# A change to a kernel

A Trainium2 kernel in raw Bass for eight cores. Each change is traced through the code before it is run; then its result is given, and at the end why.

## The inputs

From the reference program:

~~~python
kernel_name = 'mk_flamingo_gated_d1_seqx_r4_ea8c8d'
~~~

The reference program's inputs, by name, type and shape, before any split over the cores:

~~~text
x: float32 [8, 256, 1024]
ctx_4096: float32 [8, 256, 1024]
g_xattn: float32 [1]
g_ffn: float32 [1]
L0_ffn_rmsnorm_weight: float32 [1024]
L0_ffn_Wg: float32 [2752, 1024]
L0_ffn_Wu: float32 [2752, 1024]
L0_ffn_Wd: float32 [1024, 2752]
~~~

## The kernel

This version passes the check below. Parts that the changes do not touch are left out, as marked.

~~~python
import math
from contextlib import ExitStack
import concourse.bass as bass
from concourse import mybir
from concourse.alu_op_type import AluOpType as ALU
F32 = mybir.dt.float32
BF16 = mybir.dt.bfloat16
F16 = mybir.dt.float16
ACT = mybir.ActivationFunctionType
AX_X = mybir.AxisListType.X
CORES = 8
P = 128
B, L, D, I = 8, 2 * P, 1024, 2752
HALF = D // 2
HEADS = HALF // P
NT = L // P
NK = D // P
NI = -(-I // P)
LAST = I - (NI - 1) * P
# ... lines 20 to 24 left out
TAKEN = -3.0e38
LN_EPS = 1e-5
RMS_EPS = 1e-6
# ... lines 28 to 34 stand in the diff
ROW_PAIRS = 8
GS_SLOTS = 3
WORK_BANKS = 4
# ... lines 38 to 41 left out
C_INV = 6 * P
C_AGG = C_INV + 4 * P
C_SUM = C_AGG + 4 * P
C_IDENT = C_SUM + P
C_END = C_IDENT + P
def dft_constants():
# ... lines 48 to 50 left out
    for eo in range(2):
# ... lines 52 to 58 left out
        u[P - 1] += m[P:].sum(axis=0)
# ... lines 60 to 73 left out
        for kind, (m, a) in enumerate(((inv_plain, inv_plain), (inv_corr, inv_agg))):
# ... lines 75 to 87 left out
    return [(a, min(a + NK, NI)) for a in range(0, NI, NK)]
Q_AFTER = 9
RMS_LOAD = 9
# ... lines 91 to 106 stand in the diff
        TRANSPOSED += [("q", t) for t in range(NT)]
    for _t in range(NT):
        if _u == H_AFTER[_t]:
            TRANSPOSED += [("h%d" % _t, n) for n in range(len(HIDDEN_TILES))]
    TRANSPOSED += [(_u, n) for n in range(len(tiles_of(_u)))]
# ... lines 112 to 128 stand in the diff
def work_use(*name):
    at = WORK.index(name)
    return at % WORK_BANKS, sum(WORK[n] is not None for n in range(at % WORK_BANKS, at, WORK_BANKS))
def transposed_before(u, n):
    return TRANSPOSED.index((u, n))
def split(u):
    return I if u < UNITS - 1 else LAST_SPLIT
def rounded_before(u):
    return 2 * u if u < NI else 2 * NI - 1 + u - NI
def products_before(n):
    return n + sum(1 for _, p in STEPS[:n] if p == PAIRS - 1)
def program(nc, io, out):
    ctx = ExitStack()
    with ctx:
# ... lines 143 to 147 left out
        xl = sb("xl", [P, NT, D])
        raw = sb("raw", [P, WD_SLOTS * I])
# ... lines 150 to 152 left out
        ws = sb("ws", [P, 32, 2])
        rw = sb("rw", [P, UNITS, 2])
        gs_2 = sb("gs_2", [P, 4 * P])
        hmax = sb("hmax", [P, NT, len(GROUPS)])
# ... lines 157 to 159 left out
        bn = sb("bn", [P, 2, NT, 2, 6])
# ... lines 161 to 167 left out
        veps, rstd, nmr, veps2, rstd2, rr2, ms, ms2, r2, a, amx, smax, s, rs, sc = col[:15]
        hm, s_127, s2, rs2, s2g, sc2 = col[15:21]
        mv = cols[:, 48:52].rearrange("p (t k) -> p t k", t=NT)
        mv2 = cols[:, 52:56].rearrange("p (t k) -> p t k", t=NT)
        REGION = 24 * D + P // 2
        region = sb("region", [P, REGION])
        taken = [0]
        def part(n):
            taken[0] += n
            assert taken[0] <= REGION
            return region[:, taken[0] - n:taken[0]]
# ... lines 179 to 184 left out
        ck = part(2 * D).rearrange("p (t d) -> p t d", t=NT)
        KS = [quarters(part(2 * D)) for _ in range(2)]
        US = [quarters(part(2 * D)) for _ in range(2)]
        PT, S1_0 = (quarters(part(2 * D)) for _ in range(2))
        folds = part(2 * D)
        qf, kf = halves(folds[:, 0:D]), halves(folds[:, D:2 * D])
        S1, WS = [S1_0, PT], [halves(part(D)), halves(folds[:, 0:D])]
        qn = halves(part(D))
        CR = heads(part(D))
        R_room = part(D)
        R = heads(R_room)
        w_rms = ck[:, 0, :]
        W = heads(part(D))
        WT = halves(part(D))
        ODD = heads(part(HALF))
        taken[0] = 0
        hid = part(NT * I).rearrange("p (t i) -> p t i", t=NT)
# ... lines 202 to 212 stand in the diff
        work = ctx.enter_context(nc.psum_tensor("work", [P, WORK_BANKS, 512], F32))
        slots = ctx.enter_context(nc.psum_tensor("slots", [P, T_SLOTS, NK, P], F16))
# ... lines 215 to 220 left out
        k_swapped = sem("k_swapped")
        u_swapped = [sem(f"u_swapped{h}") for h in range(2)]
        x_in = [[sem(f"x_in{t}_{c}") for c in range(2)] for t in range(NT)]
        ctx_in = [sem(f"ctx_in{h}") for h in range(2)]
        fold_done = [sem(f"fold_done{h}") for h in range(2)]
        gu_in = [sem(f"gu_in{n}") for n in range(GU_SLOTS)]
        wd_in = [sem(f"wd_in{n}") for n in range(WD_RING)]
# ... lines 228 to 234 left out
        row_scale_done = sem("row_scale_done")
# ... lines 236 to 258 left out
        weighted_done = sem("weighted_done")
        held_prod_done = sem("held_prod_done")
# ... lines 261 to 290 left out
        ident = const[:, C_IDENT:C_END]
        def table(first, j):
            return const[:, first + j * P:first + (j + 1) * P]
# ... lines 294 to 318 stand in the diff
            return work[:, b, :]
        def freed(*name):
            return bank_free[work_use(*name)[0]]
        def wait_emptied(eng, *name):
            b, n = work_use(*name)
            eng.wait_ge(bank_free[b], n + 1)
        def down_tiles(j):
            if j < 4:
                return wdT_0[:, :, j * P:(j + 1) * P]
            to = wdT_1 if j < 6 else wdT_2
            return to[:, :, j % 2 * P:(j % 2 + 1) * P]
        def hidden_columns(p):
            return 2 * p * P, min(2 * (p + 1) * P, I)
        x_d = io["x"].rearrange("(t p) d -> p t d", p=P)
        c_d = io["ctx"].rearrange("(t p) d -> p t d", p=P)
        wd_d = io["wd"].rearrange("(j p) i -> j p i", p=P)
        out_d = out.rearrange("(t p) d -> p t d", p=P)
        block = ctx.enter_context(nc.Block())
        @block.sync
        def _(sp):
# ... lines 339 to 356 stand in the diff
                last = ck[P - 1:P, 1, h * HALF:(h + 1) * HALF]
                for dst, src in ((US[h][64:P, 1], US[h][0:64, 0]), (US[h][1:64, 1], US[h][65:P, 0]),
                                 (US[h][0:1, 1, 1], US[h][64:65, 0, 1]),
                                 (US[h][0:1, 1, 0], last)):
                    sp.dma_start(dst, src).then_inc(u_swapped[h], 16)
            for h in range(2):
                c = slice(h * HALF, (h + 1) * HALF)
                sp.dma_start(ck[:, :, c], c_d[:, :, c]).then_inc(ctx_in[h], 16)
                if h == 0:
                    sp.dma_start(const[:, 0:C_FWDS], io["const"][:, 0:C_FWDS]).then_inc(fwd_in, 16)
                    for t in range(NT):
                        for half in range(2):
                            d = slice(half * HALF, (half + 1) * HALF)
                            sp.dma_start(xl[:, t, d], x_d[:, t, d]).then_inc(x_in[t][half], 16)
                    sp.dma_start(const[:, C_FWDS:C_FWDU], io["const"][:, C_FWDS:C_FWDU]).then_inc(fwds_in, 16)
                    load(0)
                    load(1)
                    for first, end in ((C_IDENT, C_END), (C_FWDU, C_AGG)):
                        sp.dma_start(const[:, first:end], io["const"][:, first:end]).then_inc(const_in, 16)
# ... lines 376 to 386 stand in the diff
            sp.dma_start(w_rms, io["w_rms"].partition_broadcast(P)).then_inc(rms_in, 16)
            for u in [*range(RMS_LOAD, DOWN_LOAD), NI, *range(DOWN_LOAD, NI), *range(NI + 1, UNITS)]:
                load(u)
            for n, (_, t, first, c) in enumerate(FINALS):
                last = n == len(FINALS) - 1
                sp.wait_ge(added_by_dve if last else added_by_pool, 1 if last else n + 1)
                sp.dma_start(out_d[:, t, first:first + c], xl[:, t, first:first + c]).then_inc(result_out, 16)
            sp.wait_ge(result_out, 16 * len(FINALS))
        @block.gpsimd
        def _(pool):
            done = [0]
            def weights(end):
                for u in range(done[0], end):
                    pool.wait_ge(row_inverse_done, u + 1)
                    if u < NI:
                        for g in range(2 if u < NI - 1 else 1):
                            pool.tensor_scalar(raw_gu(u)[:, g, :], raw_gu(u)[:, g, :], rw[:, u, g:g + 1], LOW_MAGIC,
                                               ALU.mult, ALU.add).then_inc(rounded_by_pool, 1)
                    else:
                        t = raw_wd(u - NI)[:, 0:split(u)]
                        pool.tensor_scalar(t, t, rw[:, u, 0:1], LOW_MAGIC, ALU.mult, ALU.add).then_inc(rounded_by_pool, 1)
                done[0] = max(end, done[0])
            def fold_second():
                c = slice(HALF, D)
                pool.wait_ge(ctx_in[1], 16)
                for dst, src, reader in ((kf, ck[:, :, c], "ks"), (qf, qn, "q")):
                    if reader == "q":
                        pool.wait_ge(queries_done, 4)
                    full(pool, reader, 0, 1)
                    pool.tensor_tensor(dst[:, 0, :], src[:, 0, :], src[:, 1, :], ALU.add).then_inc(fold_done[1], 1)
                    pool.tensor_tensor(dst[:, 1, :], src[:, 0, :], src[:, 1, :], ALU.subtract).then_inc(fold_done[1], 1)
            def key_products(h):
                for i in range(2):
# ... lines 420 to 429 stand in the diff
            pool.wait_ge(var_done, 1)
            pool.tensor_tensor(rstd, veps, minus_half[:, :], ALU.pow).then_inc(rstd_done, 1)
            weights(1)
# ... lines 433 to 442 stand in the diff
                pool.tensor_tensor(rstd2[:, t:t + 1], veps2[:, t:t + 1], minus_half[:, 0:1], ALU.pow).then_inc(rstd2_done, 1)
                pool.wait_ge(mean_sq_eps_done, t + 1)
                pool.tensor_tensor(r2[:, t:t + 1], ms2[:, t:t + 1], minus_half[:, 0:1], ALU.pow).then_inc(rms_root_done, 1)
            def multiply(n):
# ... lines 447 to 449 left out
                if p < PAIRS - 1:
                    v = gs[n % GS_SLOTS].rearrange("p (u g c) -> p u g c", u=2, g=2)
                    pool.tensor_tensor(hid[:, t, c0:c1].rearrange("p (u c) -> p u c", u=2), v[:, :, 0, :], v[:, :, 1, :],
                                       ALU.mult).then_inc(hidden_done, 1)
                else:
                    v = gs[n % GS_SLOTS]
                    pool.tensor_tensor(hid[:, t, c0:c0 + P], v[:, 0:P], v[:, P:2 * P], ALU.mult).then_inc(hidden_done, 1)
                    pool.tensor_tensor(hid[:, t, c0 + P:c1], v[:, 2 * P:2 * P + LAST], v[:, 2 * P + LAST:3 * P],
                                       ALU.mult).then_inc(hidden_done, 1)
            weights(Q_AFTER + 1)
            for n in range(len(STEPS)):
                multiply(n)
                weights(MAXED[n])
# ... lines 463 to 467 left out
            weights(UNITS - 2)
            add(0)
            weights(UNITS)
# ... lines 471 to 473 left out
        def _(act):
            done = [0]
            def empty_slot(at, out_ap, src):
                act.wait_ge(slot_full, at + 1)
                act.activation(out_ap, src, ACT.Copy, bias=-HALF_MAGIC).then_inc(slot_free, 1)
            def weights(end):
                for u in range(done[0], end):
                    if WT_SLOTS <= u < NI:
                        full(act, "gu", step_of(1, (u - WT_SLOTS) // 2))
                    j = u - NI
                    if j >= 6:
                        full(act, "gu", step_of(1, 5))
                    for n, (b0, b1) in enumerate(tiles_of(u)):
                        at = transposed_before(u, n)
                        dst = wT[:, u % WT_SLOTS, n] if u < NI else down_tiles(j)[:, b0:b1, :]
                        empty_slot(at, dst, slots[:, at % T_SLOTS, 0:b1 - b0, :])
                done[0] = max(end, done[0])
            def spread_scales(p):
# ... lines 492 to 498 stand in the diff
                act.activation(dst[:, 0:c], full(act, "sc", p)[:, 0:c], ACT.Copy).then_inc(freed("sc", p), 1)
            def normalise_second():
                act.wait_ge(fold_done[0], 4)
                for t in range(NT):
                    act.activation(qn[:, t, :], xl[:, t, HALF:D], ACT.Identity,
                                   bias=nmr[:, t:t + 1], scale=rstd[:, t:t + 1]).then_inc(queries_done, 1)
            def empty(out_ap, *name):
                act.activation(out_ap, full(act, *name), ACT.Copy).then_inc(freed(*name), 1)
            def keys(h):
                for i in range(2):
                    empty(KS[h][:, 0, i, :], "k", h, i)
# ... lines 510 to 515 stand in the diff
            def odd(h):
                if h == 1:
                    act.wait_ge(corr_done, 2)
                act.activation(ODD[:, :, :], heads(full(act, "corr", h, 1)), ACT.Copy).then_inc(freed("corr", h, 1), 1)
            def exponents(h):
                act.wait_ge(nmax_done, h + 1)
                if h == 1:
                    full(act, "wt", 0, 1)
# ... lines 524 to 529 left out
            def weight_spectra(h, step):
                if step == 0:
                    if h == 1:
                        full(act, "wf", 0, 3)
                    for i in range(2):
                        empty(WT[:, i, :], "wt", h, i)
                else:
                    for i in range(2):
                        empty(WS[h][:, i, :], "wf", h, i)
# ... lines 539 to 541 left out
            act.activation(ident16[:, :], ident, ACT.Copy).then_inc(ident_done, 1)
            act.wait_ge(gate_in, 32)
            act.activation(tanhs[:, :], gates[:, :], ACT.Tanh).then_inc(gate_done, 1)
# ... lines 545 to 556 stand in the diff
            weights(5)
            exponents(1)
            normalise_weights(1)
# ... lines 560 to 570 stand in the diff
                t, p = STEPS[n]
                wait_emptied(act, "gu", n)
                if p < PAIRS - 1:
                    v = gs[n % GS_SLOTS].rearrange("p (u g c) -> p u g c", u=2, g=2)[:, :, 0, :]
                    act.activation(v, v, ACT.Silu, scale=s[:, t:t + 1]).then_inc(silu_done, 1)
                else:
                    for v in (gs[n % GS_SLOTS][:, 0:P], gs[n % GS_SLOTS][:, 2 * P:2 * P + LAST]):
                        act.activation(v, v, ACT.Silu, scale=s[:, t:t + 1]).then_inc(silu_done, 1)
            def hidden_tiles(t):
# ... lines 580 to 587 stand in the diff
            hidden_tiles(0)
            weights(H_AFTER[1])
            spread_scales(PAIRS)
            hidden_tiles(1)
            weights(UNITS)
            spread_scales(PAIRS + 1)
        @block.vector
        def _(dve):
            done = [0]
            def link(ins, s_, n):
                ins.then_inc(s_, 1)
# ... lines 599 to 605 stand in the diff
                    dve.wait_ge(wd_in[j % WD_RING], 16 * (j // WD_RING + 1))
                    src = raw_wd(j)
                n = 2 if u < NI - 1 else 1
                dve.tensor_reduce(am[:, u, 0:n], src, AX_X, ALU.max, apply_absolute_value=True).then_inc(row_max_done, 1)
            def row_scales(u, end):
                n = 2 if u < NI - 1 else 1
                dve.wait_ge(row_max_done, end)
                dve.tensor_scalar(ws[:, u:end, 0:n], am[:, u:end, 0:n], 1.0 / QMAX, 1e-8, ALU.mult,
                                  ALU.max).then_inc(row_scale_done, end - u)
            def inverse_scales(u, end):
                n = 2 if u < NI - 1 else 1
                dve.wait_ge(row_scale_done, end)
                dve.reciprocal(rw[:, u:end, 0:n], ws[:, u:end, 0:n]).then_inc(row_inverse_done, end - u)
            def weights(end):
                for u in range(done[0], end):
                    largest_rows(u)
                    row_scales(u, u + 1)
                    inverse_scales(u, u + 1)
                done[0] = max(end, done[0])
            def fold(dst, src, n):
                dve.tensor_tensor(dst[:, n, :], src[:, 0, :], src[:, 1, :],
                                  (ALU.add, ALU.subtract)[n]).then_inc(fold_done[0], 1)
            def products(h):
                if h == 1:
                    full(dve, "corr", 0, 0)
                for i in range(2):
                    full(dve, "q", h, i)
                b = work_use("q", h, 0)[0]
                queries = work[:, b:b + 2, :]
                for n in range(2):
                    if (n, h) == (1, 1):
                        dve.wait_ge(k_swapped, 32)
# ... lines 638 to 640 left out
                    dve.tensor_tensor(PT[:, n], queries, KS[h][:, n], ALU.mult).then_inc(products_done, 1)
# ... lines 642 to 644 left out
            def correlations(h):
                even = heads(full(dve, "corr", h, 0))
                wait_emptied(dve, "corr", h, 1)
                if h == 1:
                    dve.wait_ge(exp_done, HEADS)
                dve.tensor_tensor(CR[:, :, 0:P], even, ODD[:, :, :], ALU.add).then_inc(corr_done, 1)
# ... lines 651 to 657 stand in the diff
                    dve.max(M1[:, n, :], CR[:, n, :]).then_inc(top8_done, 1)
                for n in range(HEADS):
                    dve.wait_ge(top8_done, HEADS * h + n + 1)
# ... lines 661 to 666 stand in the diff
                dve.wait_ge(top16_done, HEADS * (h + 1))
                link(dve.memset(M2[:, :, TOPK - 8:8], TAKEN), pad_done, h + 1)
                for n in range(HEADS):
                    dve.match_replace(R[:, n, :], M2[:, n, :], R[:, n, :], TAKEN).then_inc(taken16_done, 1)
            def keep(h):
                for n in range(HEADS):
                    dve.wait_ge(taken16_done, HEADS * h + n + 1)
                    dve.wait_ge(exp_done, HEADS * h + n + 1)
                    dve.scalar_tensor_tensor(out=W[:, n, :], in0=R[:, n, :], scalar=-1.0e38, in1=W[:, n, :],
                                             op0=ALU.is_lt, op1=ALU.mult, accum_out=Z[:, n:n + 1]).then_inc(mask_done, 1)
# ... lines 677 to 680 left out
            def weighted(h):
                dve.wait_ge(u_swapped[h], 64)
                for i in (2, 3):
                    full(dve, "wf", h, i)
                b = work_use("wf", h, 2)[0]
                spectrum = work[:, b:b + 2, :]
                for k in range(2):
                    dve.tensor_tensor(S1[h][:, k], US[h][:, k], spectrum, ALU.mult).then_inc(weighted_done, 1)
# ... lines 689 to 694 stand in the diff
                dve.scalar_tensor_tensor(out=xl[:, t, c], in0=full(dve, "agg", h, t), scalar=tanhs[:, 0:1],
                                         in1=xl[:, t, c], op0=ALU.mult, op1=ALU.add).then_inc(x1_done, 1)
                dve.wait_ge(x1_done, 2 * h + t + 1)
                dve.sem_inc(freed("agg", h, t), 1)
                dve.bn_stats(bn[:, 1, t, h, :], xl[:, t, c]).then_inc(stats2_done, 1)
# ... lines 700 to 702 left out
            for t in range(NT):
# ... lines 704 to 707 left out
            for t in range(NT):
# ... lines 709 to 712 left out
            dve.scalar_tensor_tensor(out=nmr, in0=mv[:, :, 0], scalar=-1.0, in1=rstd,
                                     op0=ALU.mult, op1=ALU.mult).then_inc(shift_done, 1)
            dve.wait_ge(shift_done, 1)
            for t in range(NT):
                dve.tensor_scalar(qn[:, t, :], xl[:, t, 0:HALF], rstd[:, t:t + 1], nmr[:, t:t + 1], ALU.mult,
# ... lines 718 to 721 left out
            dve.wait_ge(set_up, 2)
            weights(1)
# ... lines 724 to 742 stand in the diff
                dve.bn_aggr(mv2[:, t, :], bn[:, 1, t, :, :]).then_inc(mean2_done, 1)
                dve.wait_ge(mean2_done, t + 1)
                dve.tensor_scalar(veps2[:, t:t + 1], mv2[:, t, 1:2], LN_EPS, None, ALU.add).then_inc(var2_done, 1)
                dve.scalar_tensor_tensor(out=U[:, t, :], in0=xl[:, t, :], scalar=mv2[:, t, 0:1], in1=w_rms,
                                         op0=ALU.subtract, op1=ALU.mult).then_inc(centred_done, 1)
# ... lines 748 to 751 left out
            def mean_square(t):
                dve.wait_ge(rstd2_done, t + 1)
                link(dve.tensor_tensor(one(rr2, t), one(rstd2, t), one(rstd2, t), ALU.mult), rstd2_sq_done, t + 1)
                link(dve.tensor_tensor(one(ms, t), one(rr2, t), mv2[:, t, 1:2], ALU.mult), mean_sq_done, t + 1)
                dve.tensor_scalar(one(ms2, t), one(ms, t), RMS_EPS, None, ALU.add).then_inc(mean_sq_eps_done, 1)
            def token_scales(t):
                dve.wait_ge(rms_root_done, t + 1)
                link(dve.tensor_tensor(one(a, t), one(rstd2, t), one(r2, t), ALU.mult), norm_scale_done, t + 1)
                dve.wait_ge(token_max_done, t + 1)
                link(dve.tensor_tensor(one(smax, t), one(amx, t), one(a, t), ALU.mult), scaled_max_done, t + 1)
                link(dve.tensor_scalar(one(s, t), one(smax, t), 1.0 / QMAX, 1e-8, ALU.mult, ALU.max), token_scale_done, t + 1)
                link(dve.reciprocal(one(rs, t), one(s, t)), token_inverse_done, t + 1)
                dve.tensor_tensor(one(sc, t), one(a, t), one(rs, t), ALU.mult).then_inc(round_scale_done, 1)
                dve.tensor_scalar(one(s_127, t), one(s, t), 1.0 / QMAX, None, ALU.mult).then_inc(scale_127_done, 1)
            dve.wait_ge(rms_in, 16)
            residual(1, 0)
            normalised(0)
            mean_square(0)
            residual(1, 1)
# ... lines 771 to 773 left out
            weights(Q_AFTER + 1)
            token_scales(1)
            def gate(n):
                p = STEPS[n][1]
                bank = full(dve, "gu", n)
                wait_emptied(dve, "sc", p)
# ... lines 780 to 786 stand in the diff
                for n in range(groups[0], end):
                    t, p = STEPS[n]
                    for g, (p0, p1) in enumerate(GROUPS):
# ... lines 790 to 795 left out
            def rounded(t):
                if t == 0:
                    dve.wait_ge(scale_127_done, NT)
                dve.wait_ge(group_done, GROUPS_OF[t])
                link(dve.tensor_reduce(one(hm, t), hmax[:, t, :], AX_X, ALU.max), hidden_max_done, t + 1)
                link(dve.tensor_scalar(one(s2, t), one(hm, t), one(s_127, t), 1e-8, ALU.mult, ALU.max), hidden_scale_done, t + 1)
                link(dve.reciprocal(one(rs2, t), one(s2, t)), hidden_inverse_done, t + 1)
                link(dve.tensor_tensor(one(sc2, t), one(rs2, t), one(s, t), ALU.mult), hidden_factor_done, t + 1)
                for b0, b1 in HIDDEN_TILES:
                    x = hid[:, t, b0 * P:min(b1 * P, I)]
                    dve.tensor_scalar(x, x, one(sc2, t), LOW_MAGIC, ALU.mult, ALU.add).then_inc(hidden_rounded, 1)
                dve.tensor_scalar(one(s2g, t), one(s2, t), tanhs[:, 1:2], None, ALU.mult).then_inc(out_scale_done, 1)
            for n in range(len(STEPS)):
                gate(n)
                largest_of_groups(n - 1)
                if n == step_of(0, PAIRS - 1) + 2:
                    rounded(0)
                weights(MAXED[n])
            largest_of_groups(len(STEPS))
            rounded(1)
            def scale_down(n):
                name, t, first, c = FINALS[n]
                wait_emptied(dve, "sc", PAIRS + first // (4 * P))
                if n >= 2:
                    dve.wait_ge(added_by_pool, n - 1)
                dve.scalar_tensor_tensor(out=o[n % 2][:, 0:c], in0=full(dve, *name)[:, 0:c], scalar=one(s2g, t),
                                         in1=wsd_rows[:, first:first + c], op0=ALU.mult, op1=ALU.mult).then_inc(down_scaled, 1)
# ... lines 823 to 825 left out
            dve.wait_ge(out_scale_done, NT)
            weights(UNITS - 2)
# ... lines 828 to 831 left out
            dve.tensor_scalar(t, t, rw[:, u, 0:1], LOW_MAGIC, ALU.mult, ALU.add).then_inc(rest_rounded, 1)
# ... lines 833 to 839 left out
        def _(pe):
            done = [0]
            def use(*name):
                b, n = work_use(*name)
                if n:
                    pe.wait_ge(bank_free[b], n)
                return work[:, b, :]
            def filled(mm, *name):
                mm.then_inc(bank_full[work_use(*name)[0]], 1)
            def slot(u, n):
                at = transposed_before(u, n)
                if at >= T_SLOTS:
                    pe.wait_ge(slot_free, at - T_SLOTS + 1)
                return slots[:, at % T_SLOTS]
            def weights(end):
                for u in range(done[0], end):
                    for n, (b0, b1) in enumerate(tiles_of(u)):
                        dst = slot(u, n)
                        for blk in range(b0, b1):
                            if u < NI:
                                if blk == b0:
                                    pe.wait_ge(rounded_by_pool, rounded_before(u) + n + 1)
                                src = raw_gu(u)[:, n, (blk - b0) * P:(blk - b0 + 1) * P]
                                mm = pe.transpose(dst[:, blk - b0, :], low(src), ident16[:, :])
                            else:
                                if blk == 0:
                                    pe.wait_ge(rounded_by_pool, rounded_before(u) + 1)
                                if u == UNITS - 1 and blk == split(u) // P:
                                    pe.wait_ge(rest_rounded, 1)
                                r = rows(blk)
                                mm = pe.transpose(dst[0:r, blk - b0, :], low(raw_wd(u - NI)[:, blk * P:blk * P + r]),
                                                  ident16[:, :])
                        mm.then_inc(slot_full, 1)
                done[0] = max(end, done[0])
# ... lines 874 to 886 left out
            def held(h):
                last = ck[:, 1, h * HALF:(h + 1) * HALF].unsqueeze(1).broadcast_to([P, 2, HALF])
                spectrum("u", C_FWDU, last, h)
            def correlations(h):
                pe.wait_ge(products_done, 2 * (h + 1))
                for eo in (1, 0):
                    bank = heads(use("corr", h, eo))
                    for n in range(HEADS):
                        for kind in range(2):
                            mm = pe.matmul(bank[:, n, :], PT[:, kind, eo, n * P:(n + 1) * P], table(C_INV, 2 * kind + eo),
                                           start=(kind == 0), stop=(kind == 1))
                    filled(mm, "corr", h, eo)
            def weight_transposes(h):
                pe.wait_ge(weights_done, HEADS * (h + 1))
                for half in range(2):
                    bank = use("wt", h, half)
                    for n in range(HEADS):
                        mm = pe.transpose(bank[:, n * P:(n + 1) * P], W[:, n, half * P:(half + 1) * P], ident)
                    filled(mm, "wt", h, half)
            def weight_spectra(h):
                for i in range(4):
                    if i % 2 == 0:
                        wait_emptied(pe, "wt", h, i // 2)
                    filled(pe.matmul(use("wf", h, i), table(C_FWD, i % 2), WT[:, i // 2, :], start=True, stop=True),
                           "wf", h, i)
            def aggregate(h, t):
                bank = use("agg", h, t)
                if t == 0:
                    pe.wait_ge(weighted_done, 2 * (h + 1))
                    for j in range(4):
                        pe.matmul(bank, table(C_AGG, j), S1[h][:, j // 2, j % 2, :], start=(j == 0), stop=False)
                    pe.wait_ge(key_prod_done, 2 * (h + 1))
                    for j in range(4):
                        mm = pe.matmul(bank, table(C_AGG, j), KS[h][:, j // 2, j % 2, :], start=False, stop=(j == 3))
                else:
                    pe.wait_ge(held_prod_done, 2 * (h + 1))
                    for j in range(4):
# ... lines 924 to 929 stand in the diff
            pe.wait_ge(ident_done, 1)
            weights(1)
            correlations(0)
# ... lines 933 to 951 stand in the diff
                for k in range(NK):
                    mm = pe.transpose(dst[:, k, :], low(U[:, t, k * P:(k + 1) * P]), ident16[:, :])
                mm.then_inc(slot_full, 1)
            def gate_up(n):
                t, p = STEPS[n]
                bank = use("gu", n)
# ... lines 958 to 960 left out
                at = 2 * p % WT_SLOTS
                for k in range(NK):
                    x = qT[:, k, t * P:(t + 1) * P]
                    if p < PAIRS - 1:
                        w = wT[:, at:at + 2].rearrange("p s g k c -> p (s g) k c")[:, :, k, :]
                        mm = pe.matmul(bank, x, w, start=(k == 0), stop=(k == NK - 1))
                    else:
                        pe.matmul(bank[:, 0:2 * P], x, wT[:, at, :, k, :], start=(k == 0), stop=(k == NK - 1))
                if p == PAIRS - 1:
                    for k in range(NK):
                        mm = pe.matmul(bank[:, 2 * P:3 * P], qT[:, k, t * P:(t + 1) * P], wT[:, at + 1, 0, k, :],
                                       start=(k == 0), stop=(k == NK - 1))
                filled(mm, "gu", n)
            def hidden_tiles(t):
                for n, (b0, b1) in enumerate(HIDDEN_TILES):
                    dst = slot("h%d" % t, n)
                    pe.wait_ge(hidden_rounded, len(HIDDEN_TILES) * t + n + 1)
                    for i in range(b0, b1):
# ... lines 979 to 997 stand in the diff
                if n == Q_STEP:
                    queries(1)
                weights(TURNED[n])
                if n in SPREAD_AT:
                    spread(SPREAD_AT[n])
            hidden_tiles(0)
            def down(bank, t, j, weights_of):
                u = NI + j + weights_of.shape[2] // P - 1
                at = max(transposed_before(u, len(tiles_of(u)) - 1), transposed_before("h%d" % t, len(HIDDEN_TILES) - 1))
                pe.wait_ge(slot_free, at + 1)
                for i in range(NI):
                    n = rows(i)
                    mm = pe.matmul(bank, q2[0:n, i, t * P:(t + 1) * P], weights_of[0:n, i, :],
                                   start=(i == 0), stop=(i == NI - 1))
                return mm
            weights(H_AFTER[1])
            spread(PAIRS)
            filled(down(use("down", 0, 0), 0, 0, wdT_0), "down", 0, 0)
            hidden_tiles(1)
            weights(H_AFTER[1] + 1)
            filled(down(use("down", 1, 0), 1, 0, wdT_0), "down", 1, 0)
            weights(UNITS - 2)
            bank = use("down", 0, 1)
            down(bank[:, 0:2 * P], 0, 4, wdT_1)
            filled(down(use("down", 1, 1)[:, 0:2 * P], 1, 4, wdT_1), "down", 1, 1)
            weights(UNITS)
            spread(PAIRS + 1)
            filled(down(bank[:, 2 * P:4 * P], 0, 6, wdT_2), "down", 0, 1)
            filled(down(use("last")[:, 0:2 * P], 1, 6, wdT_2), "last")
INPUTS = {"x": "x", "ctx": "ctx_4096", "g_x": "g_xattn", "g_f": "g_ffn", "w_rms": "L0_ffn_rmsnorm_weight",
          "wd": "L0_ffn_Wd"}
def kernel(**inputs):
# ... lines 1030 to 1036 left out
    arrays["wgu"] = np.ascontiguousarray(
        np.stack([gate[:whole].reshape(NI - 1, P, D), up[:whole].reshape(NI - 1, P, D)], axis=2))
# ... lines 1039 to 1043 left out
    io = {k[3:]: nc.dram_tensor(k, a.shape, mybir.dt.from_np(a.dtype), kind="ExternalInput").ap()
# ... lines 1045 to 1049 left out
~~~

## The check

Each version is built for the chip and then run in the instruction-level simulator with its race detector on. The run must end, and the outputs must be finite and agree with the reference within bounds. A version can fail by a data race, a semaphore race, a deadlock, NaN or inf, wrong values, a read of memory that it has not written, or a refusal by the build. The simulator fills memory that was never written with NaN and refuses most reads of bytes that still belong to an earlier tile.

## Change 1, to the kernel above

~~~diff
--- before.py
+++ after.py
@@ -28,7 +28,9 @@
 assert 8 < TOPK < 16 and LAST == P // 2 and B == CORES
 UNITS = NI + NK
 PAIRS = NI // 2
-GU_SLOTS, WD_SLOTS = 4, 3
+WD_SLOTS = 3
+SLOT_OF = [0, 1, 2, 3, 0, 1, 2, 3, 0, 1, 4, 2, 3, 5, 6, 7, 0, 1, 4, 2, 3, 5]
+GU_SLOTS = 8
 WD_RING = WD_SLOTS + 1
 LAST_SPLIT = 7 * P
 WT_SLOTS = 14
@@ -91,16 +93,16 @@
 DOWN_LOAD = 21
 STEPS = [(0, 0), (0, 1), (0, 2), (0, 3), (1, 0), (0, 4), (1, 1), (0, 5), (1, 2), (1, 3), (0, 6), (1, 4), (0, 7), (1, 5),
          (0, 8), (1, 6), (0, 9), (0, 10), (1, 7), (1, 8), (1, 9), (1, 10)]
-MAXED = [11, 12, 13, 14, 15, 16, 17, 18, 19, 20, 21, 22, 23, 23, 24, 24, 25, 25, 26, 26, 26, 26]
-TURNED = [9, 9, 9, 10, 10, 11, 12, 13, 14, 15, 16, 17, 18, 19, 21, 22, 22, 23, 23, 24, 25, 25]
+MAXED = [11, 12, 13, 14, 15, 16, 17, 18, 19, 20, 21, 22, 23, 23, 24, 25, 25, 26, 26, 26, 26, 26]
+TURNED = [9, 9, 10, 12, 13, 14, 15, 16, 17, 18, 19, 20, 21, 22, 23, 23, 24, 25, 25, 26, 26, 26]
 def step_of(t, p):
     return STEPS.index((t, p))
 def evicted(n):
     free = sum(1 for t, _ in STEPS[:n + 1] if t == 1)
     return min(TURNED[n], WT_SLOTS + 2 * free) if TURNED[n] <= NI else TURNED[n]
 HIDDEN_TILES = [(0, 8), (8, 16), (16, NI)]
-H_AFTER = (25, 26)
-Q_STEP = 3
+H_AFTER = (26, 26)
+Q_STEP = 2
 TRANSPOSED = []
 for _u in range(UNITS):
     if _u == Q_AFTER:
@@ -112,17 +114,15 @@
 GROUPS = [(0, 4), (4, 8), (8, 10), (10, 11)]
 _LAST = [max(n for n, (t, _) in enumerate(STEPS) if t == h) for h in range(2)]
 GROUPS_OF = [sum(1 for _, p in STEPS[:n + 1] if any(p == g[1] - 1 for g in GROUPS)) for n in _LAST]
-SPREAD_AT = {3: 4, 5: 5, 7: 6, 9: 7, 11: 8, 13: 9, 15: 10}
-SPREAD_FIRST = 4
+SPREAD_AT = {0: 2, 1: 3, 2: 4, 4: 5, 6: 6, 8: 7, 10: 8, 12: 9, 14: 10}
 FINALS = [(("down", 0, 0), 0, 0, 4 * P), (("down", 1, 0), 1, 0, 4 * P), (("down", 1, 1), 1, 4 * P, 2 * P),
           (("down", 0, 1), 0, 4 * P, 4 * P), (("last",), 1, 6 * P, 2 * P)]
 def _two(*names):
     return [name + (i,) for name in names for i in range(2)]
 WORK = (_two(("k", 0), ("ks", 0), ("q", 0)) + [("corr", 0, 1), ("corr", 0, 0)]
-        + _two(("k", 1), ("u", 0), ("q", 1), ("u", 1)) + [("corr", 1, 1), ("corr", 1, 0)] + _two(("wt", 0))
-        + [("wf", 0, i) for i in range(4)] + [("agg", 0, 0), ("agg", 0, 1)] + _two(("wt", 1))
-        + [("wf", 1, i) for i in range(4)] + [("agg", 1, 0), ("agg", 1, 1)]
-        + [("sc", p) for p in range(SPREAD_FIRST)]
+        + _two(("k", 1), ("u", 0), ("q", 1), ("u", 1)) + [("sc", 0), None, ("corr", 1, 1), ("corr", 1, 0)] + _two(("wt", 0))
+        + [("wf", 0, i) for i in range(4)] + [("agg", 0, 0), None] + _two(("wt", 1))
+        + [("wf", 1, i) for i in range(4)] + [("agg", 0, 1), ("agg", 1, 0), ("agg", 1, 1), ("sc", 1)]
         + [name for n in range(len(STEPS))
            for name in ([("gu", n)] + ([("sc", SPREAD_AT[n])] if n in SPREAD_AT else []))]
         + [("sc", PAIRS), ("down", 0, 0), ("down", 1, 0), ("down", 0, 1), ("down", 1, 1), ("sc", PAIRS + 1), ("last",)])
@@ -202,11 +202,14 @@
         q2 = part(NI * L // 2).bitcast(BF16).rearrange("p (n l) -> p n l", n=NI)
         wdT_0 = part(NI * 2 * P).bitcast(BF16).rearrange("p (n d) -> p n d", n=NI)
         wdT_1 = part(NI * P).bitcast(BF16).rearrange("p (n d) -> p n d", n=NI)
+        more_raw = region[:, 4 * 2 * D:8 * 2 * D]
         qT = part(NK * L // 2).bitcast(BF16).rearrange("p (k l) -> p k l", k=NK)
         U_room = part(max(NT * D, I))
         U = U_room[:, 0:NT * D].rearrange("p (t d) -> p t d", t=NT)
-        srow = part(ROW_PAIRS * 4 * P).rearrange("p (n c) -> p n c", n=ROW_PAIRS)
+        srow_room = part(ROW_PAIRS * 4 * P).rearrange("p (n c) -> p n c", n=ROW_PAIRS)
         wdT_2 = wT[:, 8:11].rearrange("p s g k c -> p (s g k c)")[:, 0:NI * 2 * P].rearrange("p (n d) -> p n d", n=NI)
+        def srow(p):
+            return srow_room[:, (p + 5) % ROW_PAIRS, :]
         gs = [const[:, 0:4 * P], const[:, 4 * P:8 * P], gs_2[:, :]]
         wsd_rows = const[:, 8 * P:16 * P]
         o = gs[0:2]
@@ -294,25 +297,31 @@
         def low(ap):
             return ap.bitcast(F16).rearrange("p (n two) -> p n two", two=2)[:, :, 0]
         def raw_gu(u):
-            at, n = (u % GU_SLOTS) * 2 * D, 2 if u < NI - 1 else 1
-            return raw[:, at:at + n * D].rearrange("p (g d) -> p g d", g=n)
+            at, n = (SLOT_OF[u] if SLOT_OF[u] < 4 else (SLOT_OF[u] + 2) % 4) * 2 * D, 2 if u < NI - 1 else 1
+            room = raw if SLOT_OF[u] < 4 else more_raw
+            return room[:, at:at + n * D].rearrange("p (g d) -> p g d", g=n)
         def raw_wd(j):
             if j % WD_RING == 0:
                 return U_room[:, 0:I]
-            at = (WD_SLOTS - j % WD_RING) * I
+            at = (j % WD_RING - 1) * I
             return raw[:, at:at + I]
         def raw_range(u):
             if u < NI:
-                at = (u % GU_SLOTS) * 2 * D
+                at = SLOT_OF[u] * 2 * D
                 return at, at + (2 * D if u < NI - 1 else D)
-            at = (WD_SLOTS - ((u - NI) % WD_RING or -1)) * I
+            at = ((u - NI) % WD_RING - 1) * I
             return at, at + I
         def raw_before(u):
             a0, a1 = raw_range(u)
             if u == NI:
                 return TRANSPOSED.index(("q", NT - 1)) + 1
-            over = [v for v in range(u) if raw_range(v)[0] < a1 and a0 < raw_range(v)[1]]
+            if u < NI:
+                over = [v for v in range(u) if SLOT_OF[v] == SLOT_OF[u]]
+            else:
+                over = [v for v in range(u) if (v >= NI or SLOT_OF[v] < 4) and raw_range(v)[0] < a1 and a0 < raw_range(v)[1]]
             return transposed_before(over[-1], len(tiles_of(over[-1])) - 1) + 1 if over else 0
+        def loads_before(u):
+            return sum(1 for v in range(u) if SLOT_OF[v] == SLOT_OF[u])
         def full(eng, *name):
             b, n = work_use(*name)
             eng.wait_ge(bank_full[b], n + 1)
@@ -339,18 +348,15 @@
             def load(u):
                 if raw_before(u):
                     sp.wait_ge(slot_full, raw_before(u))
+                if u < NI and SLOT_OF[u] >= 4 and not loads_before(u):
+                    full(sp, "agg", min(SLOT_OF[u] - 4, 1), 1)
                 if u < NI - 1:
-                    sp.dma_start(raw_gu(u), io["wgu"][u]).then_inc(gu_in[u % GU_SLOTS], 16)
+                    sp.dma_start(raw_gu(u), io["wgu"][u]).then_inc(gu_in[SLOT_OF[u]], 16)
                 elif u == NI - 1:
-                    sp.dma_start(raw_gu(u)[:, 0, :], io["wgu_last"]).then_inc(gu_in[u % GU_SLOTS], 16)
+                    sp.dma_start(raw_gu(u)[:, 0, :], io["wgu_last"]).then_inc(gu_in[SLOT_OF[u]], 16)
                 else:
                     j = u - NI
                     sp.dma_start(raw_wd(j), wd_d[j]).then_inc(wd_in[j % WD_RING], 16)
-            def swap_keys():
-                for i in range(2):
-                    wait_emptied(sp, "k", 1, i)
-                for to in (0, 64):
-                    sp.dma_start(KS[1][to:to + 64, 1], KS[1][64 - to:P - to, 0]).then_inc(k_swapped, 16)
             def swap_held(h):
                 for i in range(2):
                     wait_emptied(sp, "u", h, i)
@@ -376,11 +382,10 @@
             for n, name in enumerate(("g_x", "g_f")):
                 sp.dma_start(gates[:, n:n + 1], io[name].partition_broadcast(P)).then_inc(gate_in, 16)
             for u in range(2, RMS_LOAD):
-                if u == GU_SLOTS:
+                if u == 4:
                     sp.dma_start(const[:, C_AGG:C_IDENT], io["const"][:, C_AGG:C_IDENT]).then_inc(agg_in, 16)
                 load(u)
-                if u == GU_SLOTS:
-                    swap_keys()
+                if u == 4:
                     swap_held(0)
             swap_held(1)
             sp.wait_ge(u_swapped[1], 64)
@@ -420,10 +425,10 @@
                     wait_emptied(pool, "wf", h, i)
                 for k in range(2):
                     pool.tensor_tensor(KS[h][:, k], KS[h][:, k], WS[h], ALU.mult).then_inc(key_prod_done, 1)
-            def held_products(h):
+            def held_products():
                 for k in range(2):
-                    pool.wait_ge(weighted_done, 2 * h + k + 1)
-                    pool.tensor_tensor(US[h][:, k], US[h][:, k], WS[h], ALU.mult).then_inc(held_prod_done, 1)
+                    pool.wait_ge(weighted_done, k + 1)
+                    pool.tensor_tensor(US[0][:, k], US[0][:, k], WS[0], ALU.mult).then_inc(held_prod_done, 1)
             pool.memset(minus_half[:, :], -0.5).then_inc(set_up, 1)
             pool.memset(ws[:, :, :], 0.0).then_inc(set_up, 1)
             pool.wait_ge(set_up, 2)
@@ -433,10 +438,9 @@
             fold_second()
             weights(5)
             key_products(0)
-            held_products(0)
+            held_products()
             weights(6)
             key_products(1)
-            held_products(1)
             weights(Q_AFTER)
             for t in range(NT):
                 pool.wait_ge(var2_done, t + 1)
@@ -492,7 +496,7 @@
                 if ROW_PAIRS <= p < PAIRS:
                     wait_emptied(act, "gu", step_of(1, p - ROW_PAIRS))
                 if p < PAIRS:
-                    dst = srow[:, p % ROW_PAIRS, :]
+                    dst = srow(p)
                 else:
                     dst = wsd_rows[:, (p - PAIRS) * 4 * P:(p - PAIRS + 1) * 4 * P]
                 c = 3 * P if p == PAIRS - 1 else 4 * P
@@ -510,6 +514,11 @@
                 if h == 0:
                     for i in range(2):
                         empty(KS[h][:, 1, i, :], "ks", h, i)
+            def swap_keys():
+                for i in range(2):
+                    wait_emptied(act, "k", 1, i)
+                for to in (0, 64):
+                    act.dma_start(KS[1][to:to + 64, 1], KS[1][64 - to:P - to, 0]).then_inc(k_swapped, 16)
             def held(h):
                 for i in range(2):
                     empty(US[h][:, 0, i, :], "u", h, i)
@@ -545,12 +554,14 @@
             weights(1)
             odd(0)
             keys(1)
+            swap_keys()
             held(0)
             exponents(0)
             weights(2)
             normalise_weights(0)
             held(1)
             weights(3)
+            spread_scales(0)
             odd(1)
             weight_spectra(0, 0)
             weight_spectra(0, 1)
@@ -560,11 +571,11 @@
             weight_spectra(1, 0)
             weight_spectra(1, 1)
             weights(Q_AFTER)
-            for p in range(SPREAD_FIRST):
-                spread_scales(p)
-            for t in range(NT):
+            spread_scales(1)
+            def round_queries(t):
                 act.wait_ge(round_scale_done, t + 1)
                 act.activation(U[:, t, :], U[:, t, :], ACT.Copy, bias=LOW_MAGIC, scale=sc[:, t:t + 1]).then_inc(tokens_rounded, 1)
+            def queries(t):
                 at = transposed_before("q", t)
                 empty_slot(at, qT[:, :, t * P:(t + 1) * P], slots[:, at % T_SLOTS])
             def silu(n):
@@ -580,8 +591,13 @@
                 for n, (b0, b1) in enumerate(HIDDEN_TILES):
                     at = transposed_before("h%d" % t, n)
                     empty_slot(at, q2[:, b0:b1, t * P:(t + 1) * P], slots[:, at % T_SLOTS, 0:b1 - b0, :])
+            round_queries(0)
+            queries(0)
+            round_queries(1)
             for n in range(len(STEPS)):
                 silu(n)
+                if n == 0:
+                    queries(1)
                 if n in SPREAD_AT:
                     spread_scales(SPREAD_AT[n])
                 weights(evicted(n))
@@ -599,7 +615,7 @@
                 dve.wait_ge(s_, n)
             def largest_rows(u):
                 if u < NI:
-                    dve.wait_ge(gu_in[u % GU_SLOTS], 16 * (u // GU_SLOTS + 1))
+                    dve.wait_ge(gu_in[SLOT_OF[u]], 16 * (loads_before(u) + 1))
                     src = raw_gu(u)
                 else:
                     j = u - NI
@@ -651,7 +667,7 @@
                 dve.tensor_tensor(CR[:, :, P:L], even, ODD[:, :, :], ALU.subtract).then_inc(corr_done, 1)
                 dve.wait_ge(corr_done, 2 * (h + 1))
                 dve.sem_inc(freed("corr", h, 0), 1)
-            def largest(h):
+            def first_largest(h):
                 if h == 1:
                     dve.wait_ge(mask_done, HEADS)
                 for n in range(HEADS):
@@ -661,6 +677,7 @@
                     if n == HEADS - 1:
                         dve.tensor_scalar(nmax[:, :], M1[:, :, 0], -1.0, None, ALU.mult).then_inc(nmax_done, 1)
                     dve.match_replace(R[:, n, :], M1[:, n, :], CR[:, n, :], TAKEN).then_inc(taken8_done, 1)
+            def next_largest(h):
                 for n in range(HEADS):
                     dve.wait_ge(taken8_done, HEADS * h + n + 1)
                     dve.max(M2[:, n, :], R[:, n, :]).then_inc(top16_done, 1)
@@ -689,6 +706,12 @@
                 dve.wait_ge(weighted_done, 2 * (h + 1))
                 for i in (2, 3):
                     dve.sem_inc(freed("wf", h, i), 1)
+            def held_products():
+                for i in range(2):
+                    wait_emptied(dve, "wf", 1, i)
+                for k in range(2):
+                    dve.wait_ge(weighted_done, 2 + k + 1)
+                    dve.tensor_tensor(US[1][:, k], US[1][:, k], WS[1], ALU.mult).then_inc(held_prod_done, 1)
             def residual(h, t):
                 c = slice(h * HALF, (h + 1) * HALF)
                 dve.wait_ge(gate_done, 1)
@@ -724,19 +747,22 @@
             products(0)
             weights(3)
             correlations(0)
-            largest(0)
+            first_largest(0)
+            next_largest(0)
             keep(0)
             products(1)
             weights(5)
             correlations(1)
+            first_largest(1)
             weighted(0)
-            largest(1)
+            next_largest(1)
             keep(1)
+            weights(6)
             residual(0, 0)
-            weights(6)
-            residual(0, 1)
             weights(7)
             weighted(1)
+            held_products()
+            residual(0, 1)
             weights(9)
             def normalised(t):
                 dve.wait_ge(stats2_done, NT + t + 1)
@@ -780,7 +806,7 @@
                 if n >= GS_SLOTS:
                     dve.wait_ge(hidden_done, products_before(n - GS_SLOTS + 1))
                 c = 4 * P if p < PAIRS - 1 else 3 * P
-                dve.tensor_tensor(gs[n % GS_SLOTS][:, 0:c], bank[:, 0:c], srow[:, p % ROW_PAIRS, 0:c],
+                dve.tensor_tensor(gs[n % GS_SLOTS][:, 0:c], bank[:, 0:c], srow(p)[:, 0:c],
                                   ALU.mult).then_inc(freed("gu", n), 1)
             groups = [0]
             def largest_of_groups(end):
@@ -924,6 +950,17 @@
                         pe.matmul(bank, table(C_AGG, j), US[h][:, j // 2, j % 2, :], start=(j == 0), stop=False)
                     mm = pe.matmul(bank, const[:, C_SUM:C_SUM + P], S1[h][:, 1, 0, :], start=False, stop=True)
                 filled(mm, "agg", h, t)
+            def spread(p):
+                if p < PAIRS:
+                    columns = [(u, g) for u in (2 * p, 2 * p + 1) for g in range(2 if u < NI - 1 else 1)]
+                else:
+                    columns = [(NI + 4 * (p - PAIRS) + j, 0) for j in range(4)]
+                pe.wait_ge(row_scale_done, columns[-1][0] + 1)
+                bank = use("sc", p)
+                for n, (u, g) in enumerate(columns):
+                    mm = pe.matmul(bank[:, n * P:(n + 1) * P], ws[:, u, g:g + 1].broadcast_to([P, P]), ident,
+                                   start=True, stop=True)
+                filled(mm, "sc", p)
             pe.wait_ge(fwd_in, 16)
             spectra(0)
             pe.wait_ge(const_in, 32)
@@ -933,19 +970,22 @@
             spectra(1)
             weights(3)
             held(1)
+            spread(0)
             correlations(1)
             weight_transposes(0)
             weight_spectra(0)
             weights(5)
             pe.wait_ge(agg_in, 16)
             aggregate(0, 0)
-            aggregate(0, 1)
             weight_transposes(1)
             weight_spectra(1)
             weights(6)
+            aggregate(0, 1)
             aggregate(1, 0)
+            weights(8)
             aggregate(1, 1)
             weights(Q_AFTER)
+            spread(1)
             def queries(t):
                 dst = slot("q", t)
                 pe.wait_ge(tokens_rounded, t + 1)
@@ -979,19 +1019,6 @@
                         r = rows(i)
                         mm = pe.transpose(dst[0:r, i - b0, :], low(hid[:, t, i * P:i * P + r]), ident16[:, :])
                     mm.then_inc(slot_full, 1)
-            def spread(p):
-                if p < PAIRS:
-                    columns = [(u, g) for u in (2 * p, 2 * p + 1) for g in range(2 if u < NI - 1 else 1)]
-                else:
-                    columns = [(NI + 4 * (p - PAIRS) + j, 0) for j in range(4)]
-                pe.wait_ge(row_scale_done, columns[-1][0] + 1)
-                bank = use("sc", p)
-                for n, (u, g) in enumerate(columns):
-                    mm = pe.matmul(bank[:, n * P:(n + 1) * P], ws[:, u, g:g + 1].broadcast_to([P, P]), ident,
-                                   start=True, stop=True)
-                filled(mm, "sc", p)
-            for p in range(SPREAD_FIRST):
-                spread(p)
             queries(0)
             for n in range(len(STEPS)):
                 gate_up(n)
~~~

### Trace

1. The hunks in order.
- Constants: `SLOT_OF` has 22 entries and `GU_SLOTS = 8`. `MAXED`, `TURNED`, `H_AFTER`, `Q_STEP` and `SPREAD_AT` change.
- `WORK`: `("sc", 0)` moves early, two `None` entries appear, `("agg", 0, 1)` moves after `wf 1`.
- Region: `more_raw` is new and `srow(p)` is rotated by 5.
- `raw_gu`, `raw_wd`, `raw_range`, `raw_before` and `loads_before` change; `load` waits for `agg`.
- `swap_keys` goes from SP to ACT.
- Pool `held_products()` covers h=0 only; DVE gains one for h=1. Both increment `held_prod_done`.
- ACT splits query rounding from eviction. DVE splits `largest` and reorders `weighted` and `residual`.
- PE: `spread` moves up, `aggregate(0, 1)` moves behind `weights(6)`, `weights(8)` is added.

2. Region map in floats. ck 0–2048, KS 2048–6144, US[0] 6144–8192, US[1] 8192–10240, PT 10240–12288, S1_0 12288–14336, folds 14336–16384, WS[0] to 17408, qn to 18432, CR to 19456, R to 20480, W to 21504, WT to 22528, ODD to 23040. The later map: hid to 5504, q2 to 8320, wdT_0 to 13952, wdT_1 to 16768, qT to 17792, U_room to 20544, srow to 24640 = `REGION`.

3. Do new raw slots hit live data? Slot 4 maps to (4+2)%4=2, S1_0; slot 5 to folds with WS[1]; slot 6 to US[1]; slot 7 to PT = S1[1]. Unit 10 (slot 4) waits for `agg 0 1`, the last reader of S1[0]. Units 13, 14 and 15 wait for `agg 1 1`; PE has by then waited for `key_prod_done` 4 and `held_prod_done` 4, which cover the readers of WS[1] and US[1]. Closed.

4. Does the later map collide with those slots? wdT_0 covers slots 6 and 7 and part of slot 4 (last unit 18). ACT writes it after `slot_full` for unit 22, and PE transposes all units below 22 first. q2 touches 8192–8320, unit 14, gone by then. Unit 21 in slot 5 lies under wdT_1, first written for j=4. Closed.

5. Counts of `gu_in`: unit 18 waits 16*(1+1) on slot 4, unit 21 the same on slot 5, unit 16 waits 16*4+... checked: slot 0 holds 0, 4, 8, 16, so unit 16 waits 64, its fourth load. For the down weights, unit 23 covers raw 0–2752 (slots 0, 1; last unit 17), unit 24 covers 2752–5504 (last 19), unit 25 covers 5504–8256 (last 20). Unit 26 has range -2752..0, which only unit 22 overlaps. Closed.

6. `srow(0)` is index 5: 23104–23616, above ODD's end at 23040, so the early write is safe. p=1, 2 take 23616–24640; p=3 takes 20544–21056 over W, long dead in the loop. p=8 reuses index 5 after gu step 4. Closed.

7. Banks by `WORK` index: sc0 16→0, corr 18, 19→2, 3, wt0→0, 1, wf0→2, 3, 0, 1, agg00 26→2, None→3, wt1→0, 1, wf1→2, 3, 0, 1, agg01 34→2, agg10→3, agg11→0, sc1→1, gu0→2, sc2→3. Pairs read together (q, wf 2/3) stay at banks 0, 1. PE's order per bank matches; a `None` is not counted, so wt01 waits for four frees on bank 1 (k01, q01, k11, q11). wf11 on bank 3 waits for wf01's release. Closed.

8. Deadlock around queries? ACT does `silu(0)` then `queries(1)`, which needs PE past `gate_up(2)`. That needs gu0 freed by `gate(0)` (needs sc0, already spread) and sc1 freed by ACT earlier. `tokens_rounded` reaches 2 before `silu(0)`. PE's sc4, needing sc2 emptied, is issued after `queries(1)`. Closed.

9. Spread timing: sc5 (units 10, 11) needs `row_scale_done` 12 after PE step 4; `MAXED[1]=12`. sc10 needs 22; `MAXED[11]=22`. Step 17 consumes sc10, made at 14. `TURNED[6]=15` against `MAXED[4]=15`; `TURNED[17]=25` against `MAXED[15]=25`. With `H_AFTER=(26, 26)` the order is h0, h1, unit 26, as PE and ACT run it. Closed.

10. Prologue cycle? PE `weights(8)` needs unit 7's inverse, given in DVE `weights(9)` after `residual(0, 1)`, fed by `aggregate(0, 1)`, ahead of it on PE. `weighted(0)` needs wf 0 2, reached after `correlations(1)`. No cycle.

11. `swap_keys` on ACT: it waits until both `k 1` banks are emptied, then issues two DMAs; DVE waits for `k_swapped` 32, the full count of both. Closed.

12. DVE `held_products`: `wait_emptied(dve, "wf", 1, i)` covers WS[1]; `weighted_done` 3 and 4 cover the reads by `weighted(1)`. Both operands start at partition 0, so the operands and data are legal.

13. Who increments `held_prod_done`? Pool twice, for US[0], after `weighted_done` 1 and 2. DVE twice, for US[1]. PE waits `2 * (h + 1)`: 2 in `aggregate(0, 1)`, 4 in `aggregate(1, 1)`. Does anything order Pool's two before DVE's two?
- DVE needs wf 1 filled: PE reaches that after `aggregate(0, 0)`, which needs `key_prod_done` 2, issued by Pool before its `held_products()`.
- DVE needs `u_swapped[1]`: SP is behind load(8), which needs unit 4 transposed, rounded in Pool's `weights(5)`, again before it.
- `weights(7)` on DVE needs load(6), hence unit 2. `residual(0, 0)` needs `gate_done` and agg00.
No printed wait puts DVE behind Pool's held products. With Pool late, the count of 2 could consist of DVE's increments, or one of each.

14. Is the PE wait protected otherwise? PE's `weights(6)` first waits `rounded_by_pool` 12, unit 5, which Pool issues after `held_products()`. The Trainium skill's GPSIMD page describes the Q7 cores each running the stream in order, with an instruction complete when all eight are done, so Pool's two increments have in practice landed by then. Numbers would therefore be right. Yet the semaphore itself has two engines whose increments are mutually unordered, while PE's intermediate wait of 2 cares which ones count. Waits such as `k_swapped` 32 use the total of all increments; `bank_free` has several engines but PE's next fill orders them. This semaphore has neither property.

15. Weighing: memory reuse, banks, counts and progress all close. The one fault found is `held_prod_done`: Pool and DVE increments race, and the wait for 2 can be met by either. Indirect protection through `rounded_by_pool` leaves a real chance that the detector accepts it; otherwise the forecast is a semaphore race at `aggregate(0, 1)`, ahead of any numeric effect.

Verdict before the run: it fails with a semaphore race (chance of passing: 37 in 100).

### Result

The version passed the check.

## Why change 1 passed

A near version failed with a data race:

~~~text
RaceCondition: Single-core race (core 0)
WRITE(region) without proper synchronization with prior op WRITE(region) which is DVE instruction #96, but this WRITE is only synchronized with DVE instructions through #89. The current op is SDMA packets on HWDGE queue of SP (qSPDynamicHW) engines 0,1,2,3,4,5,6,7,8,9,10,11,12,13,14,15 (#31 on engine 0).
Prior Instruction I-846 : DVE TensorTensor wait:S[weighted_done]>=3 out=[dt.float32@region_set+8192:[[24640, 128], [1, 1024]]] in=[dt.float32@region_set+8192:[[24640, 128], [1, 1024]], dt.float32@region_set+14336:[[24640, 128], [1, 1024]]] op=AluOpType.mult  update:S[held_prod_done]++1
[cut]
~~~

From that version to this one:

~~~diff
--- before.py
+++ after.py
@@ -30,5 +30,5 @@
 PAIRS = NI // 2
 WD_SLOTS = 3
-SLOT_OF = [0, 1, 2, 3, 0, 1, 2, 3, 0, 4, 5, 1, 2, 3, 6, 7, 0, 4, 5, 1, 2, 6]
+SLOT_OF = [0, 1, 2, 3, 0, 1, 2, 3, 0, 1, 4, 2, 3, 5, 6, 7, 0, 1, 4, 2, 3, 5]
 GU_SLOTS = 8
 WD_RING = WD_SLOTS + 1
@@ -298,5 +298,5 @@
             return ap.bitcast(F16).rearrange("p (n two) -> p n two", two=2)[:, :, 0]
         def raw_gu(u):
-            at, n = SLOT_OF[u] % 4 * 2 * D, 2 if u < NI - 1 else 1
+            at, n = (SLOT_OF[u] if SLOT_OF[u] < 4 else (SLOT_OF[u] + 2) % 4) * 2 * D, 2 if u < NI - 1 else 1
             room = raw if SLOT_OF[u] < 4 else more_raw
             return room[:, at:at + n * D].rearrange("p (g d) -> p g d", g=n)
@@ -304,5 +304,5 @@
             if j % WD_RING == 0:
                 return U_room[:, 0:I]
-            at = (WD_SLOTS - j % WD_RING) * I
+            at = (j % WD_RING - 1) * I
             return raw[:, at:at + I]
         def raw_range(u):
@@ -310,6 +310,6 @@
                 at = SLOT_OF[u] * 2 * D
                 return at, at + (2 * D if u < NI - 1 else D)
-            at = (WD_SLOTS - ((u - NI) % WD_RING or -1)) * I
-            return (at, at + I) if at < WD_SLOTS * I else (9 * 2 * D, 9 * 2 * D + I)
+            at = ((u - NI) % WD_RING - 1) * I
+            return at, at + I
         def raw_before(u):
             a0, a1 = raw_range(u)
@@ -350,5 +350,5 @@
                     sp.wait_ge(slot_full, raw_before(u))
                 if u < NI and SLOT_OF[u] >= 4 and not loads_before(u):
-                    full(sp, "agg", SLOT_OF[u] // 6, 1)
+                    full(sp, "agg", min(SLOT_OF[u] - 4, 1), 1)
                 if u < NI - 1:
                     sp.dma_start(raw_gu(u), io["wgu"][u]).then_inc(gu_in[SLOT_OF[u]], 16)
~~~

The riskiest accesses are the SP loads into `more_raw`, region 8192 to 16384, while the attention phase still uses it. A load may overwrite a buffer only after its last reader and writer. For the last writer that rule comes from the race message, and the map from the code.

In the near version `SLOT_OF[u] % 4` put slot 4 at 8192, which is `US[1]`, and `SLOT_OF[u] // 6` made that load wait only for `agg 0 1`. DVE's `held_products()` rewrites `US[1]` for `aggregate(1, 1)`, which comes later. The message shows this: DVE #96, output at `region_set+8192`, against an SP load ordered only through #89. Slot 5 at 10240, `S1[1]`, likely had the same gap (not run separately).

Here `(SLOT_OF[u] + 2) % 4` puts slot 4 on `S1_0`, whose last reader is `aggregate(0, 1)`. The guard `min(SLOT_OF[u] - 4, 1)` makes slots 5, 6 and 7 wait for `agg 1 1`. PE fills that only after `key_prod_done` 4, `held_prod_done` 4 and its own reads of `S1[1]` and `US[1]`.

`held_prod_done` has two incrementing engines, but PE runs `weights(6)` before `aggregate(0, 1)`. Its wait for `rounded_by_pool` 12 follows both Pool products, so Pool's two counts are in before the wait for 2.

On a chip. No chip run of this version is shown, and a pass in the simulator leaves that open.

The trace in hindsight. The end of step 14 and step 15 are wrong. Step 14 says that `held_prod_done` has "neither property", and step 15 forecasts a semaphore race on it, although step 14 had already found that Pool's two increments are in before the wait for 2.

Step 13 is right that no printed wait puts DVE's increments behind Pool's. Its last sentence is false: it assumed that this alone lets DVE's increments make up the count of 2 while Pool is late. For the data, what matters is whether the two Pool increments are ordered before PE's wait. On Pool the order is `held_products()`, then `weights(6)`. On PE it is `weights(6)`, then `aggregate(0, 1)`. Unit 5 needs `rounded_before(5) + 2 = 12`. DVE's early increments can therefore not stand in for missing Pool ones, and the wait for 4 needs all four. Step 15 called this "Indirect protection"; for Pool's increments it is a full order through a semaphore, and the check accepted the version.

Steps 2 and 3 placed the slots and guards correctly and closed the risk that the near version's message shows. The bank indices, load counts and spread steps recount as stated.

To carry over. When loads are moved into reused space, match each slot's address to the last writer and reader of the buffer there, and to the wait guarding that slot. When two engines increment one semaphore, check whether the waiter has already been ordered behind the increments it needs; if it has not, check whether each increment that the wait did not count is ordered after the wait or after the increments that it counted; it can be a race only when it is ordered after neither.
